# Rescheduled layer-norm tail, wider fine-grained final region and one semaphore shared by constant loads and row stores in an adjacency-matmul residual-norm kernel

A Trainium2 kernel in raw Bass, reviewed for correctness before it was run.

## The reference

~~~python
import numpy as np
import jax
import jax.numpy as jnp
def _softmax(x, axis=-1):
    return jax.nn.softmax(x, axis=axis)
def _gelu(x):
    return jax.nn.gelu(x, approximate=True)
def _silu(x):
    return jax.nn.silu(x)
def _sigmoid(x):
    return jax.nn.sigmoid(x)
def _layernorm(x, axis=-1, eps=1e-05):
    m = jnp.mean(x, axis=axis, keepdims=True)
    v = jnp.var(x, axis=axis, keepdims=True)
    return (x - m) / jnp.sqrt(v + eps)
def _scatter_add(tgt, idx, src, axis=0):
    return tgt.at[idx].add(src)
def _segment_sum(src, seg, n):
    return jax.ops.segment_sum(src, seg, n)
kernel_name = 'mk_adj_resnorm_d1_adj_r2_49085e'
def setup_inputs(seed: int=0):
    np.random.seed(seed)
    _w = jnp.asarray
    def _rec_inputs():
        import jax
        import jax.numpy as jnp
        _gk = jax.random.key(seed)
        x = -0.0006008 + 1.001 * jax.random.normal(jax.random.fold_in(_gk, 1), (8192, 128), jnp.float32)
        _a = jax.random.bernoulli(jax.random.fold_in(_gk, 2), 0.000976562, (8192, 8192))
        _a = jnp.logical_or(_a, jnp.eye(8192, dtype=bool))
        _af = _a.astype(jnp.float32)
        _af = _af * jax.random.uniform(jax.random.fold_in(_gk, 3), (8192, 8192), jnp.float32, 0.05, 1)
        adj = _af
        return (x, adj)
    x, adj = _rec_inputs()
    def _L0_gnn_setup():
        import jax, jax.numpy as jnp
        import numpy as np
        N = 5000
        F = 128
        key = jax.random.key(seed)
        k1, k2 = jax.random.split(key)
        x = jax.random.normal(k1, (N, F), dtype=jnp.float32)
        A = jax.random.uniform(k2, (N, N), dtype=jnp.float32)
        W = jnp.ones((F,), dtype=jnp.float32)
        return {'input': x, 'A': A, 'W': W}
    _L0_gnn_all = _L0_gnn_setup()
    _L0_gnn_in = {k: v for k, v in _L0_gnn_all.items() if k in ('W',)}
    del _L0_gnn_all
    return {'x': x, 'adj': adj, 'L0_gnn_W': _L0_gnn_in['W']}
def reference(x, adj, L0_gnn_W):
    import jax
    import jax.numpy as jnp
    def _L0_gnn_ref(input, A, W):
        import jax, jax.numpy as jnp
        import numpy as np
        N = 5000
        F = 128
        hidden = input * W
        return A @ hidden
    x = _layernorm(x + _L0_gnn_ref(x, adj, L0_gnn_W), axis=-1)
    return x
_drawn_inputs = setup_inputs
def setup_inputs(seed=0):
    import zlib
    import numpy as np
    out = dict(_drawn_inputs(seed))
    spreads = {'L0_gnn_W': (1.0, 0.2)}
    factors = {}
    for name, (base, spread) in spreads.items():
        noise = np.random.default_rng([zlib.crc32(name.encode()), seed]).standard_normal(out[name].shape)
        drawn = base * np.exp(spread * noise) if base else spread * noise
        out[name] = jnp.asarray(drawn.astype(out[name].dtype))
    for name, factor in factors.items():
        out[name] = (out[name] * factor).astype(out[name].dtype)
    return out
~~~

## The kernel before

This version passed the check below.

~~~python
from contextlib import ExitStack
import concourse.bass as bass
from concourse import mybir
F32 = mybir.dt.float32
F32R = mybir.dt.float32r
ALU = mybir.AluOpType
ACT = mybir.ActivationFunctionType
P = 128
ROWS = 512
CHUNKS = 4
FINE = 2
RING = 4
EPS = 1e-5
COPY_AFTER = 3
TURN_AFTER = 1
STATS_AFTER = 5
SQRT_AFTER = 7
NORM_AFTER = 8
STORE_AFTER = 13
def resnorm_program(nc, x, adj, w, ident, out):
    _, NC, F = x.shape
    TILES = adj.shape[0]
    TPG = NC // CHUNKS
    GROUPS = TILES // TPG
    BLOCKS = ROWS // P
    LAPS = TPG // RING
    assert F == P and TPG % RING == 0 and GROUPS * ROWS == NC * P
    assert STORE_AFTER - RING >= NORM_AFTER
    def steps(g, k):
        if not (isinstance(g, int) and g == GROUPS - 1 and k >= TPG - FINE):
            return [(slice(0, CHUNKS), g * TPG + (k + 1))]
        made = g * TPG + (TPG - FINE) + (k - (TPG - FINE)) * CHUNKS
        return [(slice(c, c + 1), made + c + 1) for c in range(CHUNKS)]
    def is_fine(chunks):
        return chunks.stop - chunks.start < CHUNKS
    with ExitStack() as ctx:
        def sb(name, shape, dt=F32):
            return ctx.enter_context(nc.sbuf_tensor(name, shape, dt))
        def sem(name):
            return ctx.enter_context(nc.semaphore(name))
        x_sb = sb("x_sb", [P, NC, F])
        h_hi = sb("h_hi", [P, NC, F], F32R)
        h_lo = sb("h_lo", [P, NC, F], F32R)
        h_full = sb("h_full", [P, 2, CHUNKS, F])
        w_sb = sb("w_sb", [P, F])
        ident_sb = sb("ident_sb", [P, P])
        raw = sb("raw", [P, RING, CHUNKS, ROWS])
        a_hi = sb("a_hi", [P, RING, CHUNKS, ROWS], F32R)
        a_lo = sb("a_lo", [P, RING, CHUNKS, ROWS], F32R)
        yT = sb("yT", [P, ROWS])
        z = sb("z", [P, BLOCKS, F])
        stats = sb("stats", [P, BLOCKS, 6])
        mean = sb("mean", [P, BLOCKS])
        gap = sb("gap", [P, BLOCKS])
        within = sb("within", [P, BLOCKS])
        var = sb("var", [P, BLOCKS])
        root = sb("root", [P, BLOCKS])
        rstd0 = sb("rstd0", [P, BLOCKS])
        newton = sb("newton", [P, BLOCKS])
        rstd = sb("rstd", [P, BLOCKS])
        o_sb = sb("o_sb", [P, BLOCKS, F])
        sums = ctx.enter_context(nc.psum_tensor("sums", [P, 2, ROWS], F32))
        turned = ctx.enter_context(nc.psum_tensor("turned", [P, BLOCKS, F], F32))
        consts_loaded = sem("consts_loaded")
        x_loaded = [sem(f"x_loaded{i}") for i in range(2)]
        tile_loaded = [sem(f"tile_loaded{s}") for s in range(RING)]
        chunk_loaded = [[sem(f"chunk_loaded{t}_{c}") for c in range(CHUNKS)] for t in range(FINE)]
        h_made = sem("h_made")
        h_hi_made = sem("h_hi_made")
        h_lo_made = sem("h_lo_made")
        hi_made = sem("hi_made")
        lo_made = sem("lo_made")
        tile_used = sem("tile_used")
        sums_copied = sem("sums_copied")
        sums_turned = sem("sums_turned")
        z_made = sem("z_made")
        vec_step = sem("vec_step")
        var_made = sem("var_made")
        root_made = sem("root_made")
        rows_made = sem("rows_made")
        rows_stored = sem("rows_stored")
        STATS_STEPS = 1 + BLOCKS + 6
        VEC_STEPS = STATS_STEPS + 4
        block = ctx.enter_context(nc.Block())
        @block.sync
        def _(sp):
            def load(g, k):
                slot = k % RING
                for chunks, _ in steps(g, k):
                    signal = chunk_loaded[k - (TPG - FINE)][chunks.start] if is_fine(chunks) else tile_loaded[slot]
                    sp.dma_start(raw[:, slot, chunks], adj[g * TPG + k, :, chunks]).then_inc(signal, 16)
            def store(g, b0=0, b1=BLOCKS):
                sp.wait_ge(rows_made, g * BLOCKS + b1)
                sp.dma_start(out[g, :, b0:b1], o_sb[:, b0:b1]).then_inc(rows_stored, 16)
            sp.dma_start(w_sb[:, :], w[:, :].to_broadcast([P, F])).then_inc(consts_loaded, 16)
            sp.dma_start(ident_sb[:, :], ident).then_inc(consts_loaded, 16)
            for k in range(TPG):
                cs = slice(k * CHUNKS, (k + 1) * CHUNKS)
                if k >= 2:
                    sp.wait_ge(h_made, k - 1)
                sp.dma_start(x_sb[:, cs], x[:, cs]).then_inc(x_loaded[k % 2], 16)
                if k >= RING:
                    sp.wait_ge(lo_made, k - RING + 1)
                load(0, k)
            def later_group(g):
                for k in range(TPG):
                    sp.wait_ge(lo_made, g * TPG + (k - RING + 1))
                    load(g, k)
                    if k == STORE_AFTER:
                        store(g - 1)
            with sp.Fori(1, GROUPS - 1) as g:
                later_group(g)
            later_group(GROUPS - 1)
            store(GROUPS - 1, 0, BLOCKS // 2)
            store(GROUPS - 1, BLOCKS // 2, BLOCKS)
            sp.wait_ge(rows_stored, 16 * (GROUPS + 1))
        @block.scalar
        def _(act):
            def split_tile(g, k):
                slot = k % RING
                if not (isinstance(g, int) and g == 0 and k < RING):
                    act.wait_ge(tile_used, g * TPG + (k - RING + 1))
                for chunks, _ in steps(g, k):
                    if is_fine(chunks):
                        act.wait_ge(chunk_loaded[k - (TPG - FINE)][chunks.start], 16)
                    else:
                        act.wait_ge(tile_loaded[slot], (g * LAPS + (k // RING + 1)) * 16)
                    act.activation(a_hi[:, slot, chunks], raw[:, slot, chunks], ACT.Copy).then_inc(hi_made, 1)
            def copy_sums(g, bank):
                act.wait_ge(tile_used, (g + 1) * TPG)
                act.activation(yT[:, :], sums[:, bank], ACT.Copy).then_inc(sums_copied, 1)
            def take_root(g):
                act.wait_ge(var_made, g + 1)
                act.activation(root[:, :], var[:, :], ACT.Sqrt).then_inc(root_made, 1)
            for k in range(TPG):
                cs = slice(k * CHUNKS, (k + 1) * CHUNKS)
                act.wait_ge(h_made, k + 1)
                act.activation(h_hi[:, cs], h_full[:, k % 2], ACT.Copy).then_inc(h_hi_made, 1)
                split_tile(0, k)
            def later_group(g):
                for k in range(TPG):
                    split_tile(g, k)
                    if k == COPY_AFTER:
                        copy_sums(g - 1, (g - 1) % 2)
                    if k == SQRT_AFTER:
                        take_root(g - 1)
            with act.Fori(1, GROUPS - 1) as g:
                later_group(g)
            later_group(GROUPS - 1)
            copy_sums(GROUPS - 1, (GROUPS - 1) % 2)
            take_root(GROUPS - 1)
        @block.gpsimd
        def _(pool):
            for k in range(TPG):
                cs = slice(k * CHUNKS, (k + 1) * CHUNKS)
                pool.wait_ge(h_hi_made, k + 1)
                pool.tensor_tensor(h_lo[:, cs], h_full[:, k % 2], h_hi[:, cs].bitcast(F32),
                                   ALU.subtract).then_inc(h_lo_made, 1)
        @block.vector
        def _(vec):
            def split_tile(g, k):
                slot = k % RING
                for chunks, made in steps(g, k):
                    vec.wait_ge(hi_made, made)
                    vec.tensor_tensor(a_lo[:, slot, chunks], raw[:, slot, chunks],
                                      a_hi[:, slot, chunks].bitcast(F32), ALU.subtract).then_inc(lo_made, 1)
            def residual_and_stats(g):
                done = g * VEC_STEPS
                vec.wait_ge(sums_turned, g + 1)
                vec.tensor_tensor(z[:, :, :], turned[:, :, :], x_sb[:, bass.ds(g * BLOCKS, BLOCKS)],
                                  ALU.add).then_inc(vec_step, 1)
                vec.wait_ge(vec_step, done + 1)
                for b in range(BLOCKS):
                    vec.bn_stats(stats[:, b], z[:, b]).then_inc(vec_step, 1)
                vec.wait_ge(vec_step, done + (1 + BLOCKS))
                vec.tensor_tensor(mean[:, :], stats[:, :, 1], stats[:, :, 4], ALU.add).then_inc(vec_step, 1)
                vec.tensor_tensor(gap[:, :], stats[:, :, 1], stats[:, :, 4], ALU.subtract).then_inc(vec_step, 1)
                vec.tensor_tensor(within[:, :], stats[:, :, 2], stats[:, :, 5], ALU.add).then_inc(vec_step, 1)
                vec.wait_ge(vec_step, done + (4 + BLOCKS))
                vec.tensor_scalar(mean[:, :], mean[:, :], 0.5, None, ALU.mult).then_inc(vec_step, 1)
                vec.tensor_tensor(gap[:, :], gap[:, :], gap[:, :], ALU.mult).then_inc(vec_step, 1)
                vec.tensor_scalar(within[:, :], within[:, :], 1.0 / F, EPS, ALU.mult, ALU.add)\
                   .then_inc(vec_step, 1)
                vec.wait_ge(vec_step, done + (7 + BLOCKS))
                vec.scalar_tensor_tensor(out=var[:, :], in0=gap[:, :], scalar=0.25, in1=within[:, :],
                                         op0=ALU.mult, op1=ALU.add).then_inc(var_made, 1)
            def normalise(g):
                done = g * VEC_STEPS + STATS_STEPS
                vec.wait_ge(root_made, g + 1)
                vec.reciprocal(rstd0[:, :], root[:, :]).then_inc(vec_step, 1)
                vec.wait_ge(vec_step, done + 1)
                vec.scalar_tensor_tensor(out=newton[:, :], in0=rstd0[:, :], scalar=-0.5, in1=rstd0[:, :],
                                         op0=ALU.mult, op1=ALU.mult).then_inc(vec_step, 1)
                vec.wait_ge(vec_step, done + 2)
                vec.tensor_tensor(newton[:, :], newton[:, :], var[:, :], ALU.mult).then_inc(vec_step, 1)
                vec.wait_ge(vec_step, done + 3)
                vec.scalar_tensor_tensor(out=rstd[:, :], in0=newton[:, :], scalar=1.5, in1=rstd0[:, :],
                                         op0=ALU.add, op1=ALU.mult).then_inc(vec_step, 1)
                vec.wait_ge(vec_step, done + 4)
                for b in range(BLOCKS):
                    vec.tensor_scalar(o_sb[:, b], z[:, b], mean[:, b:b + 1], rstd[:, b:b + 1],
                                      ALU.subtract, ALU.mult).then_inc(rows_made, 1)
            def hidden(k):
                cs = slice(k * CHUNKS, (k + 1) * CHUNKS)
                vec.wait_ge(x_loaded[k % 2], 16 * (k // 2 + 1))
                if k >= 2:
                    vec.wait_ge(h_lo_made, k - 1)
                vec.tensor_tensor(h_full[:, k % 2], x_sb[:, cs],
                                  w_sb[:, :].unsqueeze(1).to_broadcast([P, CHUNKS, F]),
                                  ALU.mult).then_inc(h_made, 1)
            vec.wait_ge(consts_loaded, 32)
            hidden(0)
            for k in range(TPG):
                if k + 1 < TPG:
                    hidden(k + 1)
                split_tile(0, k)
            def later_group(g):
                for k in range(TPG):
                    split_tile(g, k)
                    if k == STATS_AFTER:
                        residual_and_stats(g - 1)
                    if k == NORM_AFTER:
                        normalise(g - 1)
                vec.wait_ge(rows_stored, g * 16)
            with vec.Fori(1, GROUPS - 1) as g:
                later_group(g)
            later_group(GROUPS - 1)
            residual_and_stats(GROUPS - 1)
            normalise(GROUPS - 1)
        @block.tensor
        def _(pe):
            def products(g, k, bank):
                slot = k % RING
                for chunks, made in steps(g, k):
                    pe.wait_ge(hi_made, made)
                    for c in range(chunks.start, chunks.stop):
                        pe.matmul(sums[:, bank], h_hi[:, k * CHUNKS + c], a_hi[:, slot, c],
                                  start=(k == 0 and c == 0), stop=False)
                        pe.matmul(sums[:, bank], h_lo[:, k * CHUNKS + c], a_hi[:, slot, c],
                                  start=False, stop=False)
                    pe.wait_ge(lo_made, made)
                    for c in range(chunks.start, chunks.stop):
                        mm = pe.matmul(sums[:, bank], h_hi[:, k * CHUNKS + c], a_lo[:, slot, c],
                                       start=False, stop=(k == TPG - 1 and c == CHUNKS - 1))
                mm.then_inc(tile_used, 1)
            def turn(g):
                pe.wait_ge(sums_copied, g + 1)
                for b in range(BLOCKS):
                    t = pe.transpose(turned[:, b], yT[:, b * P:(b + 1) * P], ident_sb[:, :])
                t.then_inc(sums_turned, 1)
            for k in range(TPG):
                pe.wait_ge(h_lo_made, k + 1)
                products(0, k, 0)
            pe.wait_ge(consts_loaded, 32)
            def later_group(g):
                for k in range(TPG):
                    products(g, k, g % 2)
                    if k == TURN_AFTER:
                        turn(g - 1)
            with pe.Fori(1, GROUPS - 1) as g:
                later_group(g)
            later_group(GROUPS - 1)
            turn(GROUPS - 1)
def kernel(x, adj, L0_gnn_W):
    import numpy as np
    import concourse.bacc as bacc
    from concourse.bass_utils import run_bass_kernel_spmd
    n, f = x.shape
    groups, chunks = n // ROWS, n // P
    arrays = {
        "x_l": np.ascontiguousarray(np.asarray(x).reshape(chunks, P, f).transpose(1, 0, 2)),
        "adj_l": np.ascontiguousarray(
            np.asarray(adj).reshape(groups, ROWS, chunks // CHUNKS, CHUNKS, P).transpose(0, 2, 4, 3, 1)
        ).reshape(groups * chunks // CHUNKS, P, CHUNKS, ROWS),
        "w_l": np.asarray(L0_gnn_W).reshape(1, f),
        "ident_l": np.eye(P, dtype=np.float32),
    }
    nc = bacc.Bacc("TRN2", target_bir_lowering=False, num_devices=1)
    aps = [nc.dram_tensor(name, a.shape, F32, kind="ExternalInput").ap() for name, a in arrays.items()]
    out = nc.dram_tensor("out_l", [groups, P, ROWS // P, f], F32, kind="ExternalOutput").ap()
    resnorm_program(nc, *aps, out)
    r = run_bass_kernel_spmd(nc, [arrays], core_ids=[0])
    return r.results[0]["out_l"].transpose(0, 2, 1, 3).reshape(n, f)
~~~

## The change

The kernel computes layernorm(x + A @ (x * W)) with a hi/lo float32r split, while each row group's normalisation is hidden under the next group's adjacency tiles. This version spreads the Vector work of that tail over four slots (`residual`, `variance`, `factor`, `rows`) so no single slot delays the splits for long. It moves the copy, root and store points to match, and handles the last three tiles chunk by chunk instead of the last two. It also waits for the previous store only just before `o_sb` is rewritten, using one semaphore that counts the two constant loads and then the stores.

~~~diff
--- before.py
+++ after.py
@@ -7,26 +7,25 @@
 ACT = mybir.ActivationFunctionType
 P = 128
 ROWS = 512
 CHUNKS = 4
-FINE = 2
+FINE = 3
 RING = 4
 EPS = 1e-5
-COPY_AFTER = 3
-TURN_AFTER = 1
-STATS_AFTER = 5
-SQRT_AFTER = 7
-NORM_AFTER = 8
-STORE_AFTER = 13
+COPY_AFTER = 2
+TURN_AFTER = 2
+STATS_AFTER = 6
+ROOT_AFTER = 9
+NORM_AFTER = 10
+STORE_AFTER = 15
 def resnorm_program(nc, x, adj, w, ident, out):
     _, NC, F = x.shape
     TILES = adj.shape[0]
     TPG = NC // CHUNKS
     GROUPS = TILES // TPG
     BLOCKS = ROWS // P
     LAPS = TPG // RING
     assert F == P and TPG % RING == 0 and GROUPS * ROWS == NC * P
-    assert STORE_AFTER - RING >= NORM_AFTER
     def steps(g, k):
         if not (isinstance(g, int) and g == GROUPS - 1 and k >= TPG - FINE):
             return [(slice(0, CHUNKS), g * TPG + (k + 1))]
         made = g * TPG + (TPG - FINE) + (k - (TPG - FINE)) * CHUNKS
@@ -60,9 +59,9 @@
         rstd = sb("rstd", [P, BLOCKS])
         o_sb = sb("o_sb", [P, BLOCKS, F])
         sums = ctx.enter_context(nc.psum_tensor("sums", [P, 2, ROWS], F32))
         turned = ctx.enter_context(nc.psum_tensor("turned", [P, BLOCKS, F], F32))
-        consts_loaded = sem("consts_loaded")
+        consts_then_rows = sem("consts_then_rows")
         x_loaded = [sem(f"x_loaded{i}") for i in range(2)]
         tile_loaded = [sem(f"tile_loaded{s}") for s in range(RING)]
         chunk_loaded = [[sem(f"chunk_loaded{t}_{c}") for c in range(CHUNKS)] for t in range(FINE)]
         h_made = sem("h_made")
@@ -77,9 +76,9 @@
         vec_step = sem("vec_step")
         var_made = sem("var_made")
         root_made = sem("root_made")
         rows_made = sem("rows_made")
-        rows_stored = sem("rows_stored")
+        CONSTS = 2 * 16
         STATS_STEPS = 1 + BLOCKS + 6
         VEC_STEPS = STATS_STEPS + 4
         block = ctx.enter_context(nc.Block())
         @block.sync
@@ -90,11 +89,11 @@
                     signal = chunk_loaded[k - (TPG - FINE)][chunks.start] if is_fine(chunks) else tile_loaded[slot]
                     sp.dma_start(raw[:, slot, chunks], adj[g * TPG + k, :, chunks]).then_inc(signal, 16)
             def store(g, b0=0, b1=BLOCKS):
                 sp.wait_ge(rows_made, g * BLOCKS + b1)
-                sp.dma_start(out[g, :, b0:b1], o_sb[:, b0:b1]).then_inc(rows_stored, 16)
-            sp.dma_start(w_sb[:, :], w[:, :].to_broadcast([P, F])).then_inc(consts_loaded, 16)
-            sp.dma_start(ident_sb[:, :], ident).then_inc(consts_loaded, 16)
+                sp.dma_start(out[g, :, b0:b1], o_sb[:, b0:b1]).then_inc(consts_then_rows, 16)
+            sp.dma_start(w_sb[:, :], w[:, :].to_broadcast([P, F])).then_inc(consts_then_rows, 16)
+            sp.dma_start(ident_sb[:, :], ident).then_inc(consts_then_rows, 16)
             for k in range(TPG):
                 cs = slice(k * CHUNKS, (k + 1) * CHUNKS)
                 if k >= 2:
                     sp.wait_ge(h_made, k - 1)
@@ -112,9 +111,9 @@
                 later_group(g)
             later_group(GROUPS - 1)
             store(GROUPS - 1, 0, BLOCKS // 2)
             store(GROUPS - 1, BLOCKS // 2, BLOCKS)
-            sp.wait_ge(rows_stored, 16 * (GROUPS + 1))
+            sp.wait_ge(consts_then_rows, CONSTS + 16 * (GROUPS + 1))
         @block.scalar
         def _(act):
             def split_tile(g, k):
                 slot = k % RING
@@ -141,9 +140,9 @@
                 for k in range(TPG):
                     split_tile(g, k)
                     if k == COPY_AFTER:
                         copy_sums(g - 1, (g - 1) % 2)
-                    if k == SQRT_AFTER:
+                    if k == ROOT_AFTER:
                         take_root(g - 1)
             with act.Fori(1, GROUPS - 1) as g:
                 later_group(g)
             later_group(GROUPS - 1)
@@ -163,15 +162,19 @@
                 for chunks, made in steps(g, k):
                     vec.wait_ge(hi_made, made)
                     vec.tensor_tensor(a_lo[:, slot, chunks], raw[:, slot, chunks],
                                       a_hi[:, slot, chunks].bitcast(F32), ALU.subtract).then_inc(lo_made, 1)
-            def residual_and_stats(g):
+            def residual(g):
                 done = g * VEC_STEPS
                 vec.wait_ge(sums_turned, g + 1)
                 vec.tensor_tensor(z[:, :, :], turned[:, :, :], x_sb[:, bass.ds(g * BLOCKS, BLOCKS)],
                                   ALU.add).then_inc(vec_step, 1)
                 vec.wait_ge(vec_step, done + 1)
-                for b in range(BLOCKS):
+                for b in range(BLOCKS // 2):
+                    vec.bn_stats(stats[:, b], z[:, b]).then_inc(vec_step, 1)
+            def variance(g):
+                done = g * VEC_STEPS
+                for b in range(BLOCKS // 2, BLOCKS):
                     vec.bn_stats(stats[:, b], z[:, b]).then_inc(vec_step, 1)
                 vec.wait_ge(vec_step, done + (1 + BLOCKS))
                 vec.tensor_tensor(mean[:, :], stats[:, :, 1], stats[:, :, 4], ALU.add).then_inc(vec_step, 1)
                 vec.tensor_tensor(gap[:, :], stats[:, :, 1], stats[:, :, 4], ALU.subtract).then_inc(vec_step, 1)
@@ -183,9 +186,9 @@
                    .then_inc(vec_step, 1)
                 vec.wait_ge(vec_step, done + (7 + BLOCKS))
                 vec.scalar_tensor_tensor(out=var[:, :], in0=gap[:, :], scalar=0.25, in1=within[:, :],
                                          op0=ALU.mult, op1=ALU.add).then_inc(var_made, 1)
-            def normalise(g):
+            def factor(g):
                 done = g * VEC_STEPS + STATS_STEPS
                 vec.wait_ge(root_made, g + 1)
                 vec.reciprocal(rstd0[:, :], root[:, :]).then_inc(vec_step, 1)
                 vec.wait_ge(vec_step, done + 1)
@@ -195,9 +198,11 @@
                 vec.tensor_tensor(newton[:, :], newton[:, :], var[:, :], ALU.mult).then_inc(vec_step, 1)
                 vec.wait_ge(vec_step, done + 3)
                 vec.scalar_tensor_tensor(out=rstd[:, :], in0=newton[:, :], scalar=1.5, in1=rstd0[:, :],
                                          op0=ALU.add, op1=ALU.mult).then_inc(vec_step, 1)
-                vec.wait_ge(vec_step, done + 4)
+            def rows(g):
+                vec.wait_ge(vec_step, (g + 1) * VEC_STEPS)
+                vec.wait_ge(consts_then_rows, CONSTS + 16 * g)
                 for b in range(BLOCKS):
                     vec.tensor_scalar(o_sb[:, b], z[:, b], mean[:, b:b + 1], rstd[:, b:b + 1],
                                       ALU.subtract, ALU.mult).then_inc(rows_made, 1)
             def hidden(k):
@@ -207,9 +212,9 @@
                     vec.wait_ge(h_lo_made, k - 1)
                 vec.tensor_tensor(h_full[:, k % 2], x_sb[:, cs],
                                   w_sb[:, :].unsqueeze(1).to_broadcast([P, CHUNKS, F]),
                                   ALU.mult).then_inc(h_made, 1)
-            vec.wait_ge(consts_loaded, 32)
+            vec.wait_ge(consts_then_rows, CONSTS)
             hidden(0)
             for k in range(TPG):
                 if k + 1 < TPG:
                     hidden(k + 1)
@@ -217,17 +222,22 @@
             def later_group(g):
                 for k in range(TPG):
                     split_tile(g, k)
                     if k == STATS_AFTER:
-                        residual_and_stats(g - 1)
+                        residual(g - 1)
+                    if k == STATS_AFTER + 1:
+                        variance(g - 1)
                     if k == NORM_AFTER:
-                        normalise(g - 1)
-                vec.wait_ge(rows_stored, g * 16)
+                        factor(g - 1)
+                    if k == NORM_AFTER + 1:
+                        rows(g - 1)
             with vec.Fori(1, GROUPS - 1) as g:
                 later_group(g)
             later_group(GROUPS - 1)
-            residual_and_stats(GROUPS - 1)
-            normalise(GROUPS - 1)
+            residual(GROUPS - 1)
+            variance(GROUPS - 1)
+            factor(GROUPS - 1)
+            rows(GROUPS - 1)
         @block.tensor
         def _(pe):
             def products(g, k, bank):
                 slot = k % RING
@@ -250,9 +260,9 @@
                 t.then_inc(sums_turned, 1)
             for k in range(TPG):
                 pe.wait_ge(h_lo_made, k + 1)
                 products(0, k, 0)
-            pe.wait_ge(consts_loaded, 32)
+            pe.wait_ge(consts_then_rows, CONSTS)
             def later_group(g):
                 for k in range(TPG):
                     products(g, k, g % 2)
                     if k == TURN_AFTER:
~~~

## The check

The check is the build for the chip, then a run in the instruction-level simulator with its race detector on. The run must end, and the outputs must be finite and agree with the reference within bounds. The ways it can end:

A. it passes
B. a data race: two accesses to the same memory (SBUF, PSUM or DRAM) that nothing orders, a PSUM bank conflict among them
C. a semaphore race: a wait that different increments can meet, or an increment or clear that is not ordered with a wait and can change what the wait sees
D. deadlock or hang: instructions wait on each other for ever, whether the build finds the cycle, the simulator stops, or the run times out
E. NaN or inf turns up in an output or on the way
F. wrong values: finite, but they differ from the reference by more than the check allows
G. a read of memory that was never written or still holds another tile's data, or an access out of bounds
H. the build refuses the kernel: no space, an operand or instruction that the hardware rules do not allow, or a check of the builder such as low-precision accumulation
I. the chip stops the program with an error

## The review, before the run

Sizes: NC=64, TPG=16, GROUPS=16, BLOCKS=4, RING=4.

**Shared semaphore `consts_then_rows`.**
- The constants bring it to 32 and each store adds 16. There are 15 whole-group stores and two halves, so the final wait `CONSTS + 16 * (GROUPS + 1)` = 304 is exact.
- `rows(g)` waits for `CONSTS + 16 * g`, which is stores 0..g-1. That covers the last reader of `o_sb`.
- Store g is issued only after `rows_made` reaches 4(g+1), which follows that wait. So no later store can help satisfy it, and only one whole-group store is in flight.
- PE's late wait for `CONSTS` precedes `turn(0)` in PE's program. Store 0 needs `rows(0)`, which needs `sums_turned`, so no store increment can overlap that wait.
- The last two half stores overlap, but only the full total is waited for.

**`vec_step`.** Each group counts 1 + 4 + 3 + 3 = 11, and `factor` adds 4. `(g + 1) * VEC_STEPS` = 15(g+1) equals the old `done + 4` wait. The halves of `bn_stats` add 2 and 2 before the wait for 5. `z` is waited for before the first half, and that wait also covers the second.

**FINE = 3.**
- Tiles 13..15 of group 15 use `made` = 253 + 4(k-13) + c + 1. The counts before them end at 253, so there is no gap.
- `chunk_loaded` has three rows and indices 0..2.
- SP's largest `lo_made` wait is 252 (tile 11), below the fine region. `tile_used` still rises once per tile, to 256.

**Deadlock.**
- In group g, ACT splits tiles 0..2 and then copies. PE needs only tiles 0..2 before `turn(g-1)`, and the copy needs only group g-1 finished.
- `residual` after tile 6 needs that turn. `variance` comes after tile 7, ACT's root after tile 9 and `factor` after tile 10, each behind its producer.
- SP blocks on the store after loading tile 15. `rows` after tile 11 needs no later load.
- `rows(15)` needs store 14, which SP issues after `rows_made` = 60, already reached in group 15.

**PSUM.**
- ACT reads bank (g-1)%2 while PE writes g%2. PE returns to a bank only after `turn` has waited on `sums_copied`.
- `turned` is read after tile 6. PE's next `turn` follows products that wait on later `lo_made` counts, and Vector waited for the `z` add before issuing them.
- `yT` is rewritten after `tile_used` covers matmuls issued behind the transposes, as before.

**Least trusted place: the dropped `vec.wait_ge(rows_stored, g * 16)` at the end of each group.** It also ordered `rows(g-1)`, which reads `z`, `mean` and `rstd`, before the next group overwrites them.
- In groups 1..14 an explicit path remains: `rows_made`, SP's store wait, SP's next tile load, ACT's `hi_made`, then Vector's wait.
- In group 15 that path is gone, because all its loads precede `store(14)`. What remains is `rows(14)`, then the later splits' `lo_made`, PE, `sums_turned`, then `residual(15)`.
- This path assumes that a later Vector completion implies the earlier ones. The accepted version already assumes this on PE, where only the last matmul of a tile raises `tile_used`.
- The Trainium skill's VectorE page warns about an unfenced same-engine read-after-write. Here the hazard is write-after-read, with four tiles and a semaphore round trip between.

**Other.** Arithmetic, layouts and buffers are unchanged. There are about three more semaphores. `CONSTS + 16 * g` puts the integer on the left of a loop expression, unlike the old waits, so it needs reflected operators. That is a small build risk.

Chances: A 83%, B 6%, C 4%, D 2%, E 0.5%, F 1%, G 0.5%, H 2.5%, I 0.5%.

Forecast: A

## The result

The version passed the check.

## Why

The check passed. The orderings and counts below are read from the code. None of the slips named was run.

**Shared `consts_then_rows`.** The two constant loads bring it to 32. Fifteen whole-group stores and two half stores add 17 × 16, so the last wait, `CONSTS + 16 * (GROUPS + 1)`, is 304, the exact total.

In `rows`, `vec.wait_ge(consts_then_rows, CONSTS + 16 * g)` counts stores 0 to g-1. Store g cannot help to meet it, because that store waits for `rows_made`, which the following instructions raise. Without `CONSTS` here, the wait would be two stores short, and `o_sb` could be rewritten while a store still read it. With `g + 1` in place of `g`, Vector would wait for a store that needs its own rows.

**Store position.** SP's store comes after its load of tile 15. In Vector's code `rows(g - 1)` comes after `split_tile(g, 11)`. Every tile Vector needs to reach `rows(g - 1)` is therefore issued before SP stops, although the `assert` on `STORE_AFTER` is gone. With `STORE_AFTER` at 10, SP would wait at the store with tile 11 not yet loaded, and Vector would wait for tile 11 before `rows`: a deadlock.

**Root position.** `variance(g - 1)` follows Vector's tile 7, and ACT's `take_root(g - 1)` follows ACT's tile 9. With `ROOT_AFTER = 6`, ACT would wait for `var_made` before splitting tile 7, while Vector needs that split to reach `variance`.

**Copy and turn.** ACT copies after tile 2, and PE turns after the products of tile 2. ACT's copy needs only the earlier group's `tile_used`. PE's turn needs that copy, and `residual` after tile 6 needs the turn, so no cycle closes. PE returns to a `sums` bank only after `pe.wait_ge(sums_copied, g + 1)`.

**`vec_step`.** `residual` adds 1 + 2, `variance` 2 + 3 + 3 and `factor` 4, in all 15. That equals `VEC_STEPS`, so `(g + 1) * VEC_STEPS` is the same point as the old `done + 4`.

**`FINE = 3`.** In group 15, tile 12 ends at 253 and tile 13 begins at 254, so the counts run on without a gap. SP's last wait on `lo_made`, for tile 15, is 252, which is tile 11 and still whole. With `FINE = 5`, tile 11 would be fine: its first chunk would raise the count to 252, and tile 15 could overwrite `raw` chunks of tile 11 not yet split.

**`z`, `mean` and `rstd`.** The old wait at the end of each group also ordered the reads of the normalise step before the next group's writes. In loop trips 1 to 14 a path remains: `rows_made`, SP's store wait, SP's next load, ACT, `hi_made`, Vector. In group 15 no load follows `store(14)`.

There, `residual(15)` is reached through the splits issued after `rows(14)`, then PE, ACT's copy and PE's turn. That path covers the reads only if Vector's instructions complete in order.

The pass shows that the simulator and its detector accept this. It does not show whether they credit that path or simply Vector's own program order.

## On a chip

The Trainium skill's VectorE page reports stale same-engine reads after writes without a semaphore, but not the opposite case, writes after reads, which `z`, `mean` and `rstd` meet in the last group. The distance of four split tiles and a round trip through PE and ACT is in the code; a chip run is not shown. Whether the new schedule is faster is also not shown.

## The review in hindsight

The review forecast A, and that is the result. The deciding steps were the totals it worked out: 304 for the shared semaphore, 15 for `vec_step`, and 253 against 252 at the edge of the fine region. It also closed the sharing itself with "So no later store can help satisfy it, and only one whole-group store is in flight."

It picked out the dropped end-of-group wait as the place of least trust. It saw that the wait ordered more than `o_sb`, and it separated trips 1 to 14 from group 15. Putting the largest share of the remaining weight, 6 of 17 points, on B matched what the code leaves implicit there.

There is one omission, which changed nothing here, since the deleted condition still holds with the new constants (15 - 4 = 11, against 10). The diff deletes `assert STORE_AFTER - RING >= NORM_AFTER`, and the review never mentions it. Its line "`rows` after tile 11 needs no later load" covers the store, but it does not say how far the constants could move before the engines block one another. For the root it says only "each behind its producer", which gives an order of tile numbers and not the margin. The build concern over `CONSTS + 16 * g` was reasonable to raise and did not materialise.

## What to carry to other kernels

When a change drops a wait, list every buffer that the wait ordered, not only the one it was written for, and trace the last group apart from the looped ones. When one semaphore takes over two kinds of increment, add the first kind's total at every wait for the second kind and make sure that no later increment can help satisfy a partial wait; the Trainium skill's page on DMA describes how two transfers in flight on one semaphore can fill each other's count. When schedule constants move or their assertion is deleted, place each blocking wait against the tiles that its producer still needs.
